# A change to a kernel

A Trainium2 kernel in raw Bass. Each change is traced through the code before it is run; then its result is given, and at the end why.

## The inputs

From the reference program:

~~~python
kernel_name = 'mk_gnn_preln_d1_gnn_r64_00b106'
_drawn_inputs = setup_inputs
def setup_inputs(seed: int=0):
    np.random.seed(seed)
    _w = jnp.asarray
    def _rec_inputs():
        import jax
        import jax.numpy as jnp
        _gk = jax.random.key(seed)
        x = -0.0003713 + 1 * jax.random.normal(jax.random.fold_in(_gk, 1), (100000, 128), jnp.float32)
        src = jax.random.randint(jax.random.fold_in(_gk, 2), (25000,), 0, 100000, jnp.int32)
        dst = jnp.minimum((100000 * jax.random.uniform(jax.random.fold_in(_gk, 3), (25000,)) ** 2.0).astype(jnp.int32), 99999)
        _o = jnp.argsort(dst, stable=True)
        src = src[_o]
        dst = dst[_o]
        return (x, src, dst)
    x, src, dst = _rec_inputs()
    def _L0_gnn_setup():
        import jax, jax.numpy as jnp
        import numpy as np
        N = 100000
        E = 15625
        D_IN = 128
        D_OUT = 128
        key = jax.random.key(seed)
        ks = jax.random.split(key, 6)
        ego_embedding = jax.random.normal(ks[0], (N, D_IN), dtype=jnp.float32)
        norm = jax.random.uniform(ks[1], (N, 1), dtype=jnp.float32)
        src = jax.random.randint(ks[2], (E,), 0, N, dtype=jnp.int32)
        dst = jax.random.randint(ks[3], (E,), 0, N, dtype=jnp.int32)
        s = 1.0 / np.sqrt(D_IN)
        W1 = jax.random.uniform(ks[4], (D_IN, D_OUT), dtype=jnp.float32, minval=-s, maxval=s)
        W2 = jax.random.uniform(ks[5], (D_IN, D_OUT), dtype=jnp.float32, minval=-s, maxval=s)
        return {'ego_embedding': ego_embedding, 'norm': norm, 'src': src, 'dst': dst, 'W1': W1, 'W2': W2}
    _L0_gnn_all = _L0_gnn_setup()
    _L0_gnn_in = {k: v for k, v in _L0_gnn_all.items() if k in ('W1', 'W2')}
    del _L0_gnn_all
    return {'x': x, 'src': src, 'dst': dst, 'L0_gnn_W1': _L0_gnn_in['W1'], 'L0_gnn_W2': _L0_gnn_in['W2']}
def setup_inputs(seed=0):
    import zlib
    import numpy as np
    out = dict(_drawn_inputs(seed))
    spreads = {}
    factors = {'L0_gnn_W2': 3.703}
    for name, (base, spread) in spreads.items():
        noise = np.random.default_rng([zlib.crc32(name.encode()), seed]).standard_normal(out[name].shape)
        drawn = base * np.exp(spread * noise) if base else spread * noise
        out[name] = jnp.asarray(drawn.astype(out[name].dtype))
    for name, factor in factors.items():
        out[name] = (out[name] * factor).astype(out[name].dtype)
    return out
~~~

## The kernel

This version passes the check below. Parts that the changes do not touch are left out, as marked.

~~~python
from contextlib import ExitStack
import numpy as np
import concourse.bass as bass
from concourse import mybir
ALU = mybir.AluOpType
ACT = mybir.ActivationFunctionType
AX = mybir.AxisListType
F32 = mybir.dt.float32
F16 = mybir.dt.float16
BF16 = mybir.dt.bfloat16
I32 = mybir.dt.int32
P = 128
D = 128
EPS = 1e-5
NORM_MIN = 1e-12
SLOPE = 0.2
TD = 16
TE = 4
TS = TD + 2 * TE
NZ = 4
NQ = TD // 4
BUFS = 4
HS = 6
XBUFS = 12
UN = 12
class Step:
    def __init__(self, blk, r):
        self.blk, self.r = blk, r
    def __call__(self, d=0):
        return self.blk * UN + (self.r + d)
    def buf(self, d=0, n=BUFS):
        return (self.r + d) % n
    def dma(self, d=0, per=1, n=BUFS):
        return (self.blk * (UN // n) + ((self.r + d) // n + 1)) * (16 * per)
def gnn_preln_kernel(nc, x, src, dst, W1, W2, out):
    N = x.shape[0]
    E = src.shape[0]
    CH = P * TD
    STEPS = -(-N // CH)
    G = STEPS * TE
    assert G * P >= E and D == x.shape[1]
    LASTP = (N - (STEPS - 1) * CH) // TD
    assert (STEPS - 1) * CH + LASTP * TD == N
    Q = G // 2
    QW = 2 * P
    QF = E // QW
    QR = E - QF * QW
    assert QF == Q - 1 and 0 < QR < QW
    RW = G
    RL = E - (P - 1) * RW
    assert 0 < RL <= RW and 2 * (RW + 1) <= 512
    RX = RW + 1
    BEYOND = 1 << 17
    assert N < BEYOND
    PAD = float(1 << 20)
    AHEAD = 5
    LAG = AHEAD + 3
    STAGED = AHEAD + 2
    LOOPS = (STEPS - 1 - AHEAD) // UN
    srcd = nc.dram_tensor("src_rows", [Q, QW], F32).ap()
    nfd = nc.dram_tensor("same_segment", [Q, QW], BF16).ap()
    GP = G * P
    CW = 4 * P
    padded = nc.dram_tensor("padded_edges", [2, GP], I32).ap()
    sdst = nc.dram_tensor("sorted_dst", [GP + 2, 1], I32).ap()
    ssrc = nc.dram_tensor("sorted_src", [GP + 2, 1], I32).ap()
    flagd = nc.dram_tensor("late_flag", [1, 1], I32).ap()
    lated = nc.dram_tensor("edge_rows", [Q * P, 2 * D], F32).ap()
    with ExitStack() as ctx:
        def sb(name, shape, dt=F32):
            return ctx.enter_context(nc.sbuf_tensor(name, shape, dt))
        def sem(name):
            return ctx.enter_context(nc.semaphore(name))
        def sems(name, n=BUFS):
            return [sem(f"{name}{i}") for i in range(n)]
        ident = sb("ident", [P, P])
        nident = sb("nident", [P, P])
        w1 = sb("w1", [P, D])
        w2 = sb("w2", [P, D])
        eps = sb("eps", [P, 1])
        ones = sb("ones", [1, 1])
        xin = sb("xin", [P, BUFS, TD * D])
        ybuf = sb("ybuf", [P, BUFS, TD * D])
        xo = sb("xo", [P, 2, TD * D])
        ct = sb("ct", [P, 2, 4 * D])
        xs = sb("xs", [P, XBUFS, TE, D])
        xd = sb("xd", [P, XBUFS, TE, D])
        srow = sb("srow", [P, BUFS, TE * P])
        ge = sb("ge", [P, 2, TE * P], F16)
        first = sb("first", [P, 1])
        ftab = sb("ftab", [P, 2, RX], F16)
        edge = sb("edge", [P, 1])
        fcarf = sb("fcarf", [P, 1])
        ecars = sb("ecars", [P, 3])
        ecari = sb("ecari", [P, 2], I32)
        s4 = sb("s4", [P, Q, 2])
        cnt = sb("cnt", [P, TE])
        early = sb("early", [P, TE])
        deg = sb("deg", [P, TE])
        same = sb("same", [P, BUFS, TE * P], BF16)
        hs = sb("hs", [P, 2, TE, D])
        hd = sb("hd", [P, 2, TE, D])
        esum = sb("esum", [P, 2, TE * P])
        agg = sb("agg", [P, 2, TE * P])
        prod = sb("prod", [P, 2, TE * P])
        msg = sb("msg", [P, 2, TE * D])
        ye = sb("ye", [P, BUFS, TE * D])
        oe = sb("oe", [P, BUFS, TE, D])
        bst = sb("bst", [P, 2, TS * 3])
        mean = bst[:, :, 1::3]
        m2 = bst[:, :, 2::3]
        guard = sb("guard", [P, BUFS, TD + TE])
        spread = sb("spread", [P, 2, 2 * TE])
        bia = sb("bia", [P, 2, 2 * TE])
        ss = sb("ss", [P, BUFS, TD + TE])
        d2 = sb("d2", [P, TD + 3 * TE])
        dd = sb("dd", [P, TD + 3 * TE])
        rd = sb("rd", [P, 2, TD + 3 * TE])
        junk = sb("junk", [P, TD + TE, D], BF16)
        cjk = sb("cjk", [P, TE, RW], BF16)
        junk2 = cjk[:].rearrange("p t w -> p (t w)")[:, 0:HS * D].rearrange("p (r f) -> p r f", r=HS)
        idx = sb("idx", [P, STEPS + LAG, 3, 2, 2], I32)
        idl = sb("idl", [P, Q, 2], I32)
        nd = sb("nd", [P, Q, 2])
        stage = sb("stage", [P, XBUFS, 3 * TE], I32)
        lstage = sb("lstage", [P, 2, 2], I32)
        nf16 = sb("nf16", [Q, QW], BF16)
        rowi = sb("rowi", [Q, 2], I32)
        lim = sb("lim", [Q, 1])
        endc = sb("endc", [Q, 7])
        flr = sb("flr", [Q, 1])
        fli = sb("fli", [1, 1], I32)
        ucol = sb("ucol", [Q, 1])
        umax = sb("umax", [1, 1])
        ufli = sb("ufli", [1, 1], I32)
        lrow = sb("lrow", [P, 2, 2 * D])
        nat = xo[0:Q, 1, 0:5 * QW].bitcast(I32).rearrange("q (a w) -> q a w", a=5)
        natf = xo[0:Q, 0, :].rearrange("q (a w) -> q a w", a=8)
        df, nf, nl, cloc, fsm, flf, onesq, ioq = (ye[0:Q, k // 2, k % 2 * QW:(k % 2 + 1) * QW] for k in range(8))
        rows = ybuf[0:1, 0, 0:9 * P].rearrange("o (r p) -> o r p", r=9)
        iotai = oe[:, 0, :, :].rearrange("p t f -> p (t f)")[:, 0:QW].bitcast(I32)
        fdp = xo[:, 1, 5 * QW:5 * QW + 2 * RW].bitcast(I32).rearrange("p (a w) -> p a w", a=2)
        fdd = xo[:, 1, 5 * QW + 2 * RW:5 * QW + 3 * RW].bitcast(I32)
        alike, change = agg[:, 0, 0:P], agg[:, 1, 0:P]
        masks = xin[:, 0, :].rearrange("p (k w) -> p k w", k=4)
        crow, crowf, cjunk, cio = (xin[:, 1, k * CW:(k + 1) * CW] for k in range(4))
        cioi = xin[:, 2, 0:CW].bitcast(I32)
# ... lines 148 to 155 left out
        pt = ctx.enter_context(nc.psum_tensor("pt", [P, 2, 512], F32))
        pu = ctx.enter_context(nc.psum_tensor("pu", [P, 2, 512], F32))
        pe_s = ctx.enter_context(nc.psum_tensor("pe_s", [P, 512], F32))
        pe_d = ctx.enter_context(nc.psum_tensor("pe_d", [P, 512], F32))
        acc = ctx.enter_context(nc.psum_tensor("acc", [P, 512], F32))
        pe_x = ctx.enter_context(nc.psum_tensor("pe_x", [P, 512], F32))
# ... lines 162 to 218 left out
        dg_done = sem("dg_done")
        out_stored = sems("out_stored")
        late_stored = sems("late_stored")
        scattered = sems("scattered")
        s_blank = sem("s_blank")
        s_staged = sem("s_staged")
# ... lines 225 to 246 left out
        rd_ready = sem("rd_ready")
        f_done = sem("f_done")
        z_done = sem("z_done")
        half_done = sem("half_done")
# ... lines 251 to 254 left out
        lstaged = sem("lstaged")
        def steps(eng, do, last):
            for i in range(UN):
                do(Step(0, i), i)
            with eng.Fori(1, LOOPS) as blk:
                for r in range(UN):
                    do(Step(blk, r), None)
            for i in range(LOOPS * UN, last + 1):
                do(Step(LOOPS, i - LOOPS * UN), i)
        def has(i, d):
            return i is None or 0 <= i + d < STEPS
        def whole(n):
            return [(0, n // 16 * 16), (n // 16 * 16, n)] if n % 16 else [(0, n)]
        def chunk(t, s, i, d):
            if i is not None and i + d == STEPS - 1:
                return t[(STEPS - 1) * CH:N, :].rearrange("(p t) f -> p (t f)", t=TD), whole(LASTP)
            return t[bass.ds(s(d) * CH, CH), :].rearrange("(p t) f -> p (t f)", t=TD), whole(P)
        def more(i, d):
            return 16 * (len(whole(LASTP)) - 1) if i is not None and i + d == STEPS - 1 else 0
        def more_out(i, d):
            return 16 * (2 * len(whole(LASTP)) - 1) if i is not None and i + d == STEPS - 1 else 0
        block = ctx.enter_context(nc.Block())
        @block.sync
        def _(sp):
# ... lines 279 to 282 left out
            for row, shift in ((0, 0), (2, 1), (3, None)):
                rows_of = flat(src, 0, QF * QW, QF) if shift is None else flat(dst, shift, QF * QW + shift, QF)
                for lo, hi in whole(QF):
                    sp.dma_start(nat[lo:hi, row, :], rows_of[lo:hi]).then_inc(s_nat, 16)
# ... lines 287 to 303 left out
            def load_srow(s, d):
                sp.dma_start(
                    srow[:, s.buf(d), :],
                    src_flat[bass.ds(s(d) * (TE * P), TE * P)].rearrange("(o w) -> o w", o=1).to_broadcast([P, TE * P]),
                ).then_inc(srow_loaded[s.buf(d)], 16)
# ... lines 309 to 311 left out
            sp.dma_start(flagd, fli[:]).then_inc(s_flag, 16)
            def do(s, i):
                if has(i, 0):
                    if has(i, -4):
                        sp.wait_ge(f_done, s(-3))
                    src_rows, parts = chunk(x, s, i, 0)
                    for half, loaded in enumerate((x_loaded, x_loaded2)):
# ... lines 319 to 329 left out
                if i == STEPS + 3:
                    dst_rows, parts = chunk(out, s, i, -4)
                    for half, done in enumerate((half_done, last_done)):
                        f = slice(half * TD * D // 2, (half + 1) * TD * D // 2)
                        sp.wait_ge(done, 1)
                        for lo, hi in parts:
                            sp.dma_start(dst_rows[lo:hi, f], xo[lo:hi, s.buf(-4, 2), f]
                                         ).then_inc(out_stored[s.buf(-4)], 16)
                    sp.wait_ge(f_done, s(-3))
                elif has(i, -4):
                    sp.wait_ge(f_done, s(-3))
                    dst_rows, parts = chunk(out, s, i, -4)
                    for lo, hi in parts:
                        sp.dma_start(dst_rows[lo:hi], xo[lo:hi, s.buf(-4, 2), :]).then_inc(out_stored[s.buf(-4)], 16)
                if has(i, -4):
                    sp.dma_start(lated[bass.ds(s(-4) * (2 * P), 2 * P), :].rearrange("(h p) w -> p h w", h=2),
                                 oe[:, s.buf(-4), :, :].rearrange("p (h t) f -> p h (t f)", h=2)
                                 ).then_inc(late_stored[s.buf(-4)], 16)
            steps(sp, do, STEPS + 3)
            for b in range(BUFS):
                n = len(range(b, STEPS, BUFS))
                sp.wait_ge(out_stored[b], 16 * n + (more_out(STEPS - 1, 0) if b == (STEPS - 1) % BUFS else 0))
                sp.wait_ge(late_stored[b], 16 * n)
        @block.gpsimd
        def _(pool):
# ... lines 355 to 362 left out
            unsorted = pool.value_load(ufli[:], min_val=0, max_val=1)
            with pool.If(unsorted > 0):
                pool.wait_ge(u_begin, 1)
                for a, row in enumerate((0, 3)):
                    pool.dma_start(padded[a].rearrange("(q w) -> q w", q=Q), nat[:, row, :]).then_inc(u_pad, 16)
                pool.iota(cioi, pattern=[[1, CW]], base=0, channel_multiplier=0)
                pool.iota(place, pattern=[[0, 1]], base=0, channel_multiplier=1)
                pool.memset(guardi, -1).then_inc(u_iota, 1)
                pool.wait_ge(u_pad, 32)
                with nc.allow_non_contiguous_dma(reason="edges to columns, only where dst is out of order"):
                    for a in range(2):
                        for h in range(2):
                            pool.dma_start(ecol[:, h * Q:(h + 1) * Q, 1 + a],
                                           padded[a, h * Q * P:(h + 1) * Q * P].rearrange("(g p) -> p g", p=P)
                                           ).then_inc(u_cols, 16)
                pool.wait_ge(u_iota, 1)
                for at in (0, GP + 1):
                    pool.dma_start(sdst[at:at + 1, :], guardi).then_inc(u_guard, 16)
                def load_chunk(c):
                    pool.dma_start(crowi, padded[0, bass.ds(c * CW, CW)].rearrange("(o w) -> o w", o=1)
                                   .to_broadcast([P, CW])).then_inc(u_row, 16)
                load_chunk(0)
                with pool.Fori(1, GP // CW) as c:
                    pool.wait_ge(u_used, c)
                    load_chunk(c)
                pool.wait_ge(u_rank, 1)
                end_limit = pool.to_reg(GP + 1)
                def stage_group(g, b):
                    pool.tensor_copy(estage[:, b, :], ecol[:, bass.ds(g, 1), :].rearrange("p o c -> p (o c)")
                                     ).then_inc(u_staged, 1)
                def put_group(g, b, first=False, last=False):
                    if not first:
                        pool.wait_ge(u_put, g * 32)
                    pool.wait_ge(u_staged, g + 1)
                    if not last:
                        stage_group(g + 1, 1 - b)
                    for c, to in ((1, sdst), (2, ssrc)):
                        pool.indirect_dma_start(
                            out=to, out_offset=bass.IndirectOffsetOnAxis(ap=estage[:, b, 0:1], axis=0),
                            in_=estage[:, b, c:c + 1], in_offset=None, bounds_check=end_limit, oob_is_err=False,
                        ).then_inc(u_put, 16)
                stage_group(0, 0)
                put_group(0, 0, first=True)
                with pool.Fori(0, G // 2 - 1) as half:
                    put_group(half * 2 + 1, 1)
                    put_group(half * 2 + 2, 0)
                put_group(G - 1, 1, last=True)
                pool.wait_ge(u_put, 32 * G)
                pool.wait_ge(u_guard, 32)
                for row, (rows_of, at) in enumerate(((sdst, 1), (sdst, 0), (sdst, 2), (ssrc, 1))):
                    pool.dma_start(nat[:, row, :], rows_of[at:at + GP, :].rearrange("(q w) o -> q (w o)", q=Q)
                                   ).then_inc(u_back, 16)
                pool.wait_ge(s_fd, 16 * 6)
                for a in range(2):
                    pool.dma_start(fdp[a:P, a, :], sdst[1:1 + (P - a) * RW, :].rearrange("(q w) o -> q (w o)", w=RW)
                                   ).then_inc(u_back, 16)
                pool.dma_start(fdp[0:1, 1, :], sdst[1 + (P - 1) * RW:1 + P * RW, :].rearrange("(q w) o -> q (w o)", w=RW)
                               ).then_inc(u_back, 16)
            row_limit = pool.to_reg(N - 1)
            def gather(to, rows, index, limit, done):
                pool.indirect_dma_start(out=to, out_offset=None, in_=rows,
                                        in_offset=bass.IndirectOffsetOnAxis(ap=index, axis=0),
                                        bounds_check=limit, oob_is_err=False).then_inc(done, 16)
            def scatter(rows, index, done):
                pool.indirect_dma_start(out=out, out_offset=bass.IndirectOffsetOnAxis(ap=index, axis=0),
                                        in_=rows, in_offset=None,
                                        bounds_check=row_limit, oob_is_err=False).then_inc(done, 16)
            def gather_rows(s, i, d):
                b = s.buf(d, XBUFS)
                if has(i, d - XBUFS):
                    pool.wait_ge(relu_done, s(d - XBUFS + 1))
                    pool.wait_ge(f_done, s(d - XBUFS + 1))
                after = d - XBUFS + 1
                if has(i, after):
                    used = s.buf(after, XBUFS)
                    pool.wait_ge(xs_got[used], s.dma(after, TE, XBUFS))
                    pool.wait_ge(xd_got[used], s.dma(after, TE, XBUFS))
                pool.sem_inc(p_gather)
                for k in range(TE):
                    gather(xs[:, b, k, :], x, stage[:, b, k:k + 1], row_limit, xs_got[b])
                for k in range(TE):
                    gather(xd[:, b, k, :], x, stage[:, b, TE + k:TE + k + 1], row_limit, xd_got[b])
            pool.wait_ge(s_staged, 1)
            for i in range(AHEAD):
                gather_rows(Step(0, i), i, 0)
            def do(s, i):
                if i is None or i >= STAGED - AHEAD:
                    pool.wait_ge(staged, s(AHEAD - STAGED + 1))
                if has(i, AHEAD):
                    gather_rows(s, i, AHEAD)
                if has(i, -3):
                    b = s.buf(-3)
                    pool.wait_ge(f_done, s(-2))
                    pool.wait_ge(out_stored[b], s.dma(-3) + more_out(i, -3))
                    if has(i, -4):
                        pool.wait_ge(out_stored[s.buf(-4)], s.dma(-4))
                    if has(i, -6):
                        pool.wait_ge(scattered[s.buf(-6)], s.dma(-6, TE))
                    pool.sem_inc(p_scatter)
                    row = s.buf(AHEAD, XBUFS)
                    for k in range(TE):
                        scatter(oe[:, b, k, :], stage[:, row, 2 * TE + k:2 * TE + k + 1], scattered[b])
            steps(pool, do, STEPS + 2)
            pool.wait_ge(s_flag, 16)
            late = pool.value_load(flagd, min_val=0, max_val=1)
            for b in range(BUFS):
                n = len(range(b, STEPS, BUFS))
                pool.wait_ge(scattered[b], 16 * TE * n)
                pool.wait_ge(out_stored[b], 16 * n + (more_out(STEPS - 1, 0) if b == (STEPS - 1) % BUFS else 0))
                pool.wait_ge(late_stored[b], 16 * n)
            with pool.If(late > 0):
                def bring(q, b):
                    pool.tensor_copy(lstage[:, b, :], idl[:, bass.ds(q, 1), :].rearrange("p o h -> p (o h)")
                                     ).then_inc(lstaged, 1)
                    pool.dma_start(lrow[:, b, :], lated[bass.ds(q * P, P), :]).then_inc(late_got[b], 16)
                def put(q, b, times, first=False, last=False):
                    pool.wait_ge(late_got[b], times * 16 + 16)
                    if not first:
                        pool.wait_ge(late_put, q * 32)
                    pool.wait_ge(lstaged, q + 1)
                    if not last:
                        bring(q + 1, 1 - b)
                    for h in range(2):
                        scatter(lrow[:, b, h * D:(h + 1) * D], lstage[:, b, h:h + 1], late_put)
                bring(0, 0)
                put(0, 0, 0, first=True)
                with pool.Fori(0, Q // 2 - 1) as half:
                    put(half * 2 + 1, 1, half)
                    put(half * 2 + 2, 0, half + 1)
                put(Q - 1, 1, Q // 2 - 1, last=True)
                pool.wait_ge(late_put, 32 * Q)
            pool.nop()
        @block.vector
        def _(dve):
            link = [0]
            def chain(ins):
                link[0] += 1
                ins.then_inc(s_ch, 1)
                dve.wait_ge(s_ch, link[0])
            dve.memset(fdp[:, 0, :], BEYOND)
            dve.memset(fdp[:, 1, :], BEYOND)
            dve.memset(nat[:, 0, :], int(PAD))
            dve.memset(nat[:, 1:3, :], -1)
            dve.memset(nat[:, 3, :], 0).then_inc(s_filled, 1)
            dve.memset(eps[:], EPS)
            dve.memset(ones[:], 1.0)
            dve.memset(rows, 0.0)
            dve.memset(onesq, 1.0)
            dve.memset(guard[:], NORM_MIN * NORM_MIN)
            dve.memset(d2[:], 1.0)
            dve.memset(spread[:], 1.0 / D)
            dve.wait_ge(s_iota, 1)
            dve.tensor_scalar(ioq, iotai[0:Q, :], 1.0, None, ALU.add)
            chain(dve.tensor_scalar(rowi[:, 1:2], rowi[:, 0:1], 1, None, ALU.logical_shift_right))
            dve.tensor_scalar(lim[:], rowi[:, 1:2], float(CH), float(CH - 1), ALU.mult, ALU.add)
            dve.wait_ge(s_ident, 1)
            dve.tensor_scalar(nident[:], ident[:], -1.0, None, ALU.mult).then_inc(s_const, 1)
            dve.wait_ge(s_nat, 16 * (6 + 3 * len(whole(QF))))
            dve.scalar_tensor_tensor(flf, nat[:, 1, :], 0.0, nat[:, 0, :], ALU.add, ALU.is_gt, accum_out=ucol[:]
                                     ).then_inc(s_unsorted, 1)
            def local(chain):
                dve.tensor_copy(natf[:, 0, :], nat[:, 3, :])
                chain(dve.tensor_copy(df, nat[:, 0, :]))
                dve.tensor_scalar(natf[:, 1, :], df, float(N - 1), None, ALU.min)
                chain(dve.tensor_tensor(nf, nat[:, 0, :], nat[:, 1, :], ALU.is_equal))
                dve.tensor_tensor(nl, nat[:, 0, :], nat[:, 2, :], ALU.is_equal)
                dve.tensor_copy(nf16[:], nf)
                chain(dve.tensor_tensor_scan(cloc, nf, onesq, 0.0, ALU.mult, ALU.add))
                dve.tensor_copy(endc[:, 0:1], cloc[:, QW - 1:QW])
                dve.tensor_copy(endc[:, 2:3], nf[:, 0:1])
                dve.scalar_tensor_tensor(endc[:, 1:2], cloc[:, QW - 1:QW], float(QW), nf[:, 0:1],
                                         ALU.is_equal, ALU.mult)
                chain(dve.tensor_tensor(fsm, cloc, ioq, ALU.is_equal))
                chain(dve.tensor_scalar(flf, df, lim[:, 0:1], None, ALU.is_gt))
                chain(dve.tensor_tensor(natf[:, 7, :], flf, nl, ALU.max))
                chain(dve.scalar_tensor_tensor(natf[:, 3, :], natf[:, 7, :], PAD, df, ALU.mult, ALU.add))
                chain(dve.tensor_scalar(natf[:, 7, :], flf, -1.0, 1.0, ALU.mult, ALU.add))
                chain(dve.tensor_tensor(flf, natf[:, 7, :], nl, ALU.max))
                chain(dve.scalar_tensor_tensor(natf[:, 4, :], flf, PAD, df, ALU.mult, ALU.add))
                chain(dve.tensor_scalar(flf, natf[:, 4, :], float(N), None, ALU.is_lt))
                chain(dve.tensor_reduce(endc[:, 4:5], flf, AX.X, ALU.max))
            dve.wait_ge(s_unsorted, 1)
            local(chain)
            dve.wait_ge(s_urow, 1)
            chain(dve.tensor_reduce(umax[:], pe_x[0:1, 0:Q], AX.X, ALU.max))
            dve.tensor_scalar(ufli[:], umax[:], 1.0, None, ALU.min).then_inc(s_uflag, 1)
            dve.wait_ge(s_uflag, 1)
            unsorted = dve.value_load(ufli[:], min_val=0, max_val=1)
            with dve.If(unsorted > 0):
                ulink = [0]
                def uchain(ins, after=0):
                    ulink[0] += 1
                    ins.then_inc(u_ch, 1)
                    dve.wait_ge(u_ch, ulink[0] + after)
# ... lines 557 to 597 left out
            for a in range(3):
                for h in range(2):
                    row = LAG if a == 2 else 0
                    last = dve.tensor_copy(idx[:, row:row + STEPS, a, :, h],
                                           turned[a][:, h * P:h * P + Q].rearrange("p (b q) -> p b q", q=2))
# ... lines 603 to 666 left out
            def count_one(s, d, half, k):
                if k == 0:
                    dve.wait_ge(lk_done, s(d) * 2 + (half + 1))
                one = dve.tensor_scalar(cjk[:, half * 2 + k, :], pe_x[:, k * RX:k * RX + RW],
                                        s4f[:, bass.ds(s(d) * TE + (half * 2 + k), 1)], None,
                                        ALU.is_equal, ALU.add, accum_out=cnt[:, half * 2 + k:half * 2 + k + 1])
                if k == 1:
                    one.then_inc(cnt_done, 1)
            def count_early(s, d, half):
                dve.wait_ge(cnt_done, s(d) * 2 + half + 1)
                two = slice(half * 2, half * 2 + 2)
                dve.tensor_tensor(early[:, two], cjk[:, two, 0], pe_x[:, RW:2 * RX:RX], ALU.mult).then_inc(early_done, 1)
            def degrees(s, d):
                dve.wait_ge(early_done, s(d) * 2 + 2)
                dve.scalar_tensor_tensor(deg[:], cnt[:], 1.0, early[:], ALU.max, ALU.add).then_inc(dg_chain, 1)
            def norms_of(s, d):
                dve.wait_ge(dg_chain, s(d + 1))
                dve.tensor_tensor(spread[:, s.buf(d, 2), 0:TE], deg[:], ndf[:, bass.ds(s(d) * TE, TE)], ALU.mult
                                  ).then_inc(dg_done, 1)
            def edge_spread(s, d):
                dve.wait_ge(dg_done, s(d + 1))
                dve.wait_ge(edge_bn_done, s(d + 1))
                dve.scalar_tensor_tensor(d2[:, TD + TE:TD + 3 * TE], m2[:, s.buf(d, 2), TD:TS], EPS * D,
                                         spread[:, s.buf(d, 2), :], ALU.add, ALU.mult).then_inc(d2_ready, 1)
            def edge_bias(s, d):
                dve.scalar_tensor_tensor(bia[:, s.buf(d, 2), :], mean[:, s.buf(d, 2), TD:TS], -1.0,
                                         rd[:, s.buf(d - 1, 2), TD + TE:TD + 3 * TE], ALU.mult, ALU.mult
                                         ).then_inc(affine_ready, 1)
# ... lines 695 to 706 left out
            def row_pair(s, d, at, rows):
                return dve.bn_stats(bst[:, s.buf(d, 2), at * 3:(at + 2) * 3], rows)
            def stats_dense(s, d, first, last, i=None):
                b = s.buf(d)
                if first == 0:
                    dve.wait_ge(x_loaded[b], s.dma(d) + more(i, d))
                for t in range(first, last, 2):
                    if t == TD // 2:
                        dve.wait_ge(x_loaded2[b], s.dma(d) + more(i, d))
                    pair = row_pair(s, d, t, xin[:, b, t * D:(t + 2) * D].rearrange("p (r f) -> p f r", r=2))
                if last == TD:
                    pair.then_inc(bn_done, 1)
            def stats_edges(s, d, k):
                e = s.buf(d, XBUFS)
                at = k % 2 * 2
                if k == 0:
                    dve.wait_ge(xs_got[e], s.dma(d, TE, XBUFS))
                if k == 2:
                    dve.wait_ge(xd_got[e], s.dma(d, TE, XBUFS))
                rows_in = (xs, xd)[k // 2]
                pair = row_pair(s, d, TD + 2 * k, rows_in[:, e, at:at + 2, :].rearrange("p r f -> p f r"))
                if k == 3:
                    pair.then_inc(edge_bn_done, 1)
            def stats_guard(s, d):
                dve.wait_ge(bn_done, s(d + 1))
                dve.tensor_scalar(guard[:, s.buf(d), 0:TD], m2[:, s.buf(d, 2), 0:TD], NORM_MIN * NORM_MIN / D,
                                  EPS * NORM_MIN * NORM_MIN, ALU.mult, ALU.add)
            def out_edges(s, first, last, done=None):
                b, e = s.buf(-2), s.buf(-2, XBUFS)
                for t in range(first, last):
                    row = dve.scalar_tensor_tensor(oe[:, b, t, :], ye[:, b, t * D:(t + 1) * D],
                                                   rd[:, s.buf(0, 2), TD + t:TD + t + 1],
                                                   xd[:, e, t, :], ALU.mult, ALU.add)
                if done is not None:
                    row.then_inc(done, 1)
            def out_dense(s, first, last, done=None):
                b = s.buf(-2)
                for t in range(first, last):
                    f = slice(t * D, (t + 1) * D)
                    row = dve.scalar_tensor_tensor(xo[:, s.buf(-2, 2), f], ybuf[:, b, f], rd[:, s.buf(0, 2), t:t + 1],
                                                   xin[:, b, f], ALU.mult, ALU.add)
                if done is not None:
                    row.then_inc(done, 1)
            def leaky_quarter(s, q):
                yq = ybuf[:, s.buf(-1), q * 512:(q + 1) * 512]
                done = dve.scalar_tensor_tensor(yq, yq, SLOPE, yq, ALU.mult, ALU.max)
                if q == 3:
                    done.then_inc(y_done, 1)
            def last_squares(s, first, last):
                b = s.buf(-1)
                for t in range(first, last):
                    row = ybuf[:, b, t * D:(t + 1) * D]
                    one = dve.scalar_tensor_tensor(junk2[:, t, :], row, 1.0, row, ALU.mult, ALU.mult,
                                                   accum_out=ss[:, b, t:t + 1])
                return one
# ... lines 762 to 769 left out
            edge_bias(Step(0, 0), 0)
            def do(s, i):
                if has(i, -1):
                    b, h, hp = s.buf(-1), s.buf(-1, 2), s.buf(-2, 2)
                    dve.wait_ge(et_done, s())
                    dve.wait_ge(same_loaded[b], s.dma(-1))
                    if has(i, -3):
                        dve.wait_ge(em_done, s(-2))
# ... lines 778 to 808 left out
                if has(i, -2):
                    dve.wait_ge(ss_done, s(-1))
                    if i is not None and i >= STEPS:
                        dve.wait_ge(dsq_done, i - STEPS + 1)
                    norms = dve.tensor_tensor(d2[:, 0:TD + TE], ss[:, s.buf(-2), :], guard[:, s.buf(-2), :], ALU.max)
# ... lines 814 to 817 left out
                if has(i, -1):
                    leaky_quarter(s, 3)
                if i is not None and i >= STEPS - 1 and has(i, -1):
                    dve.wait_ge(y_done, s())
                    if i >= STEPS:
# ... lines 823 to 837 left out
                if has(i, -2):
                    if has(i, -6):
                        dve.wait_ge(scattered[s.buf(-2)], s.dma(-6, TE))
                        dve.wait_ge(late_stored[s.buf(-2)], s.dma(-6))
                    if has(i, -4):
                        dve.wait_ge(out_stored[s.buf(-4)], s.dma(-4))
                if i == STEPS + 1:
                    b, half = s.buf(-2), TD // 2
# ... lines 846 to 850 left out
                    last.then_inc(last_done, 1)
                    out_edges(s, 0, TE, f_done)
                elif i == STEPS:
                    out_dense(s, 0, 4)
# ... lines 855 to 857 left out
                    out_edges(s, 0, TE)
                    out_dense(s, 4, TD, f_done)
                elif i == STEPS - 1:
                    out_edges(s, 0, TE)
                    out_dense(s, 0, TD, f_done)
                else:
                    if has(i, -2):
# ... lines 865 to 878 left out
                        stats_dense(s, 1, 12, 14, i)
                    if has(i, -2):
                        out_dense(s, 4, 6)
                    if has(i, 1):
                        stats_dense(s, 1, 14, 16, i)
                    if has(i, -2):
                        out_dense(s, 6, 8)
                    if has(i, 1):
                        stats_guard(s, 1)
                    if has(i, -2):
                        out_dense(s, 8, 9)
                    if has(i, 2):
                        count_one(s, 2, 1, 0)
                    if has(i, -2):
                        out_dense(s, 9, 10)
                    if has(i, 2):
                        count_one(s, 2, 1, 1)
                    if has(i, -2):
                        out_dense(s, 10, 11)
                    if has(i, 2):
                        count_early(s, 2, 1)
                    if has(i, -2):
                        out_dense(s, 11, 12)
                    if has(i, 2):
                        degrees(s, 2)
                    if has(i, -2):
                        b, f = s.buf(-2), slice((TD - NZ) * D, TD * D)
                        dve.wait_ge(z_done, s(-1))
                        dve.tensor_tensor(xo[:, s.buf(-2, 2), f], ybuf[:, b, f], xin[:, b, f], ALU.add).then_inc(f_done, 1)
                    if has(i, 2):
                        norms_of(s, 2)
                if has(i, -1) and i != STEPS:
                    mb = msg[:, s.buf(-1, 2), :]
                    dve.wait_ge(msg_done, s())
                    dve.scalar_tensor_tensor(ye[:, s.buf(-1), :], mb, SLOPE, mb, ALU.mult, ALU.max
                                             ).then_inc(ye_done, 1)
            steps(dve, do, STEPS + 1)
        @block.scalar
        def _(act):
            def row_signs(s, d, i=None):
                h = s.buf(d, 2)
                act.wait_ge(srow_loaded[s.buf(d)], s.dma(d))
                if i is None or i + d >= 2:
                    act.wait_ge(lk_done, s(d - 1) * 2)
                act.activation(ge[:, h, :], srow[:, s.buf(d), :], ACT.Sign, bias=edge[:, 0:1]).then_inc(ge_done, 1)
            act.wait_ge(s_first, 1)
            for d in range(3):
                row_signs(Step(0, 0), d, 0)
            act.wait_ge(d2_ready, 1)
            act.activation(dd[:], d2[:], ACT.Sqrt).then_inc(dd_ready, 1)
            def do(s, i):
                def relu_quarter(q):
                    act.wait_ge(t_done, s() * NQ + (q + 1))
                    if q >= 2 or has(i, -1):
                        act.wait_ge(m_done, s() * NQ + (q - 1))
                    act.activation(ct[:, q % 2, :], pt[:, q % 2, :], ACT.Relu).then_inc(t_evac, 1)
                def copy_quarter(q):
                    act.wait_ge(m_done, s() * NQ + (q + 1))
                    act.copy(ybuf[:, s.buf(), q * 512:(q + 1) * 512], pu[:, q % 2, :]).then_inc(u_evac, 1)
                def relu_rows(to, rows, scale, bias):
                    for t in range(TE):
                        last = act.activation(to[:, t, :], rows[:, t, :], ACT.Relu, bias=bias[:, t:t + 1],
                                              scale=scale[:, t:t + 1])
                    return last
                def squares(d, first, last):
                    b = s.buf(d)
                    for t in range(first, last):
                        act.activation(junk[:, t, :], ybuf[:, b, t * D:(t + 1) * D], ACT.Square,
                                       accum_out=sums[:, b, t:t + 1])
                if has(i, 0):
                    relu_quarter(0)
                if has(i, -2) and i != STEPS + 1:
                    squares(-2, 10, 13)
                if has(i, 0):
                    relu_quarter(1)
                if has(i, -2) and i != STEPS + 1:
                    squares(-2, 13, TD)
                if has(i, 0):
                    if has(i, -4):
                        act.wait_ge(f_done, s(-3))
                    copy_quarter(0)
                if has(i, 3):
                    row_signs(s, 3, i)
                if has(i, -2):
                    b = s.buf(-2)
                    act.wait_ge(ye_done, s(-1))
                    for t in range(TE):
                        last = act.activation(junk[:, TD + t, :], ye[:, b, t * D:(t + 1) * D], ACT.Square,
                                              accum_out=sums[:, b, TD + t:TD + t + 1])
                    last.then_inc(sq_done, 1)
                if i is None or i <= STEPS:
                    act.copy(stage[:, s.buf(STAGED, XBUFS), :],
                             idx[:, bass.ds(s(STAGED), 1), :, :, :].rearrange("p o a q h -> p (o a q h)")
                             ).then_inc(staged, 1)
                if has(i, 0):
                    relu_quarter(2)
                if has(i, -2):
                    act.wait_ge(sq_done, s(-1))
                    of = HS if i is not None and i >= STEPS else 0
                    act.copy(ss[:, b, of:TD + TE], sums[:, b, of:TD + TE]).then_inc(ss_done, 1)
                if has(i, 0):
                    e, h, scs = s.buf(0, XBUFS), s.buf(0, 2), rd[:, s.buf(-1, 2), TD + TE:TD + 3 * TE]
                    act.wait_ge(affine_ready, s(1))
                    if has(i, -2):
                        act.wait_ge(et_done, s(-1))
                    relu_rows(hs[:, h], xs[:, e], scs[:, 0:TE], bia[:, h, 0:TE])
                act.wait_ge(d2_ready, s(2))
                act.wait_ge(rd_ready, s(1))
                act.activation(dd[:], d2[:], ACT.Sqrt).then_inc(dd_ready, 1)
                if has(i, 0):
                    copy_quarter(1)
                    relu_quarter(3)
                    relu_rows(hd[:, h], xd[:, e], scs[:, TE:2 * TE], bia[:, h, TE:2 * TE]).then_inc(relu_done, 1)
                if has(i, -1):
                    act.wait_ge(em_done, s())
                    if has(i, -3):
                        act.wait_ge(ye_done, s(-2))
                    act.copy(msg[:, s.buf(-1, 2), :], pe_m[:]).then_inc(msg_done, 1)
                if i is not None and i in (STEPS - 1, STEPS):
                    pass
                elif has(i, -2):
                    act.wait_ge(rd_ready, s(2))
                    for t in range(TD // 2 if i == STEPS + 1 else TD - NZ, TD):
                        row = ybuf[:, s.buf(-2), t * D:(t + 1) * D]
                        last = act.activation(row, row, ACT.Copy, scale=rd[:, s.buf(0, 2), t:t + 1])
                    last.then_inc(z_done, 1)
                late = i is not None and i >= STEPS - 1
                if has(i, -1):
                    act.wait_ge(y_done, s())
                    if not late:
                        squares(-1, 0, 3)
                if has(i, 0):
                    copy_quarter(2)
                if has(i, -1) and not late:
                    squares(-1, 3, 5)
                if has(i, 0):
                    copy_quarter(3)
                if has(i, -1):
                    squares(-1, HS if late else 5, TD if i == STEPS else 10)
            steps(act, do, STEPS + 1)
        @block.tensor
        def _(pe):
            pe.wait_ge(s_const, 1)
            pe.wait_ge(s_unsorted, 1)
            pe.matmul(pe_x[0:1, 0:Q], ucol[:, 0:1], ident[0:Q, 0:Q], start=True, stop=True).then_inc(s_urow, 1)
            pe.wait_ge(s_endc, 1)
            for a, row in enumerate((0, 1, 3, 4)):
                for h in range(2):
                    last = pe.transpose(turned[a][:, h * P:h * P + Q], natf[:, row, h * P:(h + 1) * P], ident[0:Q, 0:Q])
            last.then_inc(s_turn, 1)
            for k, c in enumerate((0, 1, 2, 4)):
                last = pe.matmul(pe_s[0:1, k * P:k * P + Q], endc[:, c:c + 1], ident[0:Q, 0:Q], start=True, stop=True)
            last.then_inc(s_ends, 1)
            pe.wait_ge(s_carryrow, 1)
            pe.matmul(pe_d[0:Q, 0:1], rows[0:1, 4, 0:Q], ones[0:1, 0:1], start=True, stop=True).then_inc(s_carry, 1)
            pe.wait_ge(s_firstc, 1)
            for k in range(2):
                last = pe.matmul(pe_s[0:1, k * P:k * P + Q], endc[:, 5 + k:6 + k], ident[0:Q, 0:Q], start=True, stop=True)
            last.then_inc(s_firsts, 1)
            pe.wait_ge(s_totalrow, 1)
            pe.matmul(pe_d[0:Q, 0:1], rows[0:1, 8, 1:Q + 1], ones[0:1, 0:1], start=True, stop=True).then_inc(s_totals, 1)
            pe.wait_ge(s_natf, 1)
            for h in range(2):
                last = pe.transpose(turned[4][:, h * P:h * P + Q], natf[:, 7, h * P:(h + 1) * P], ident[0:Q, 0:Q])
            last.then_inc(s_turn, 1)
            pe.wait_ge(s_idx, 2)
            pe.wait_ge(s_first, 1)
            pe.matmul(pe_x[:, 0:P], first[:, 0:1].to_broadcast([P, P]), ident[:], start=True, stop=True).then_inc(s_firstrow, 1)
            pe.wait_ge(s_alike, 1)
            pe.matmul(pe_x[:, P:P + 1], change, fcarf[:, 0:1], start=True, stop=True).then_inc(s_early, 1)
            pe.wait_ge(s_ftab, 1)
            pe.wait_ge(s_w, 32)
            def lookup(s, d, half, i=None):
                h = s.buf(d, 2)
                if half == 0:
                    pe.wait_ge(ge_done, s(d + 1))
                if half or i is None or i + d > 0:
                    pe.wait_ge(early_done, s(d) * 2 + half)
                for k in range(2):
                    edges = slice((half * 2 + k) * P, (half * 2 + k + 1) * P)
                    for part in range(2):
                        last = pe.matmul(pe_x[:, k * RX:(k + 1) * RX], ge[:, h, edges], ftab[:, part, :],
                                         start=part == 0, stop=part == 1)
                last.then_inc(lk_done, 1)
            for d in range(2):
                for half in range(2):
                    lookup(Step(0, 0), d, half, 0)
            def do(s, i):
                def turn_quarter(q):
                    if q >= 2 or has(i, -1):
                        pe.wait_ge(t_evac, s() * NQ + (q - 1))
                    for t in range(4):
                        f = slice(t * D, (t + 1) * D)
                        col = q * 4 + t
                        pe.matmul(pt[:, q % 2, f], xin[:, s.buf(), col * D:(col + 1) * D], ident[:],
                                  is_transpose=True, start=True, stop=False)
                        last = pe.matmul(pt[:, q % 2, f], mean[:, s.buf(0, 2), col:col + 1].to_broadcast([P, D]),
                                         nident[:], start=False, stop=True)
                    last.then_inc(t_done, 1)
                def mul_quarter(q):
                    pe.wait_ge(t_evac, s() * NQ + (q + 1))
                    if q >= 2 or has(i, -1):
                        pe.wait_ge(u_evac, s() * NQ + (q - 1))
                    for t in range(4):
                        f = slice(t * D, (t + 1) * D)
                        last = pe.matmul(pu[:, q % 2, f], ct[:, q % 2, f], w1[:], start=True, stop=True)
                    last.then_inc(m_done, 1)
# ... lines 1086 to 1106 left out
                if has(i, 0):
# ... lines 1108 to 1118 left out
                    last.then_inc(et_done, 1)
            steps(pe, do, STEPS)
def kernel(**inputs):
    import concourse.bacc as bacc
# ... lines 1123 to 1125 left out
    for name in ("x", "src", "dst", "L0_gnn_W1", "L0_gnn_W2"):
        a = np.ascontiguousarray(inputs[name])
        arrays[f"in_{name}"] = a
        args.append(nc.dram_tensor(f"in_{name}", a.shape, mybir.dt.from_np(a.dtype), kind="ExternalInput").ap())
    out = nc.dram_tensor("out", arrays["in_x"].shape, F32, kind="ExternalOutput").ap()
# ... lines 1131 to 1134 left out
~~~

## The check

Each version is built for the chip and then run in the instruction-level simulator with its race detector on. The run must end, and the outputs must be finite and agree with the reference within bounds. A version can fail by a data race, a semaphore race, a deadlock, NaN or inf, wrong values, a read of memory that it has not written, or a refusal by the build. The simulator fills memory that was never written with NaN and refuses most reads of bytes that still belong to an earlier tile.

## Change 1, to the kernel above

~~~diff
--- before.py
+++ after.py
@@ -54,7 +54,7 @@
     assert N < BEYOND
     PAD = float(1 << 20)
     AHEAD = 5
-    LAG = AHEAD + 3
+    LAG = AHEAD + 4
     STAGED = AHEAD + 2
     LOOPS = (STEPS - 1 - AHEAD) // UN
     srcd = nc.dram_tensor("src_rows", [Q, QW], F32).ap()
@@ -450,19 +450,19 @@
                     pool.wait_ge(staged, s(AHEAD - STAGED + 1))
                 if has(i, AHEAD):
                     gather_rows(s, i, AHEAD)
-                if has(i, -3):
-                    b = s.buf(-3)
-                    pool.wait_ge(f_done, s(-2))
-                    pool.wait_ge(out_stored[b], s.dma(-3) + more_out(i, -3))
-                    if has(i, -4):
-                        pool.wait_ge(out_stored[s.buf(-4)], s.dma(-4))
-                    if has(i, -6):
-                        pool.wait_ge(scattered[s.buf(-6)], s.dma(-6, TE))
+                if has(i, -4):
+                    b = s.buf(-4)
+                    pool.wait_ge(f_done, s(-3))
+                    pool.wait_ge(out_stored[b], s.dma(-4) + more_out(i, -4))
+                    if has(i, -5):
+                        pool.wait_ge(out_stored[s.buf(-5)], s.dma(-5))
+                    if has(i, -7):
+                        pool.wait_ge(scattered[s.buf(-7)], s.dma(-7, TE))
                     pool.sem_inc(p_scatter)
                     row = s.buf(AHEAD, XBUFS)
                     for k in range(TE):
                         scatter(oe[:, b, k, :], stage[:, row, 2 * TE + k:2 * TE + k + 1], scattered[b])
-            steps(pool, do, STEPS + 2)
+            steps(pool, do, STEPS + 3)
             pool.wait_ge(s_flag, 16)
             late = pool.value_load(flagd, min_val=0, max_val=1)
             for b in range(BUFS):
~~~

### Trace

1. The hunks, in order.
   - `LAG = AHEAD + 4` moves LAG from 8 to 9. It sizes `idx` as `[P, STEPS + LAG, 3, 2, 2]` and sets the row offset of the `a == 2` index plane.
   - The scatter part of the gpsimd `do` moves from distance -3 to -4. It touches the waits on `f_done`, `out_stored` and `scattered`, the `oe` slot, the `p_scatter` increment and the `stage` row.
   - `steps(pool, do, STEPS + 3)` adds one trip to the gpsimd stream.

2. The numbers. N = 100000 and CH = 128 * 16 = 2048, so STEPS = 49. G = 196 and Q = 98. LOOPS = (49 - 1 - 5) // 12 = 3. The function `steps` runs i = 0..11, then `Fori(1, 3)` gives i = 12..35, then the tail runs from 36 to `last`. The gpsimd tail used to end at i = 51 and now ends at i = 52.

3. Does the scatter still use the indices of its own rows? The vector engine writes `idx[:, row:row + STEPS, a, :, h]` with `row = LAG if a == 2 else 0`, so step j's scatter indices sit in idx row j + 9. On gpsimd `row = s.buf(AHEAD, XBUFS)` is the stage slot of idx row i + 5. That row holds scatter step i + 5 - 9 = i - 4, and the data is `oe[:, s.buf(-4)]`. At i = 4 this is idx row 9, step 0, oe slot 0. At i = 30 it is row 35, step 26, slot 2. The pairing agrees, so the new LAG matches the new distance.

4. Size of `idx`: 58 rows instead of 57, 48 bytes per partition more. Rows run 0..57, and the `a == 2` slice 9..57 fits exactly. The growth is small, and no space sum is made here.

5. Does the vector engine now wait on a scatter that is issued too late? At its trip i it waits `scattered[s.buf(-2)]` for `s.dma(-6, TE)`, which is step i - 6. Gpsimd issues step i - 6 at its trip i - 2, where it needs `f_done` of s(-3) = i - 5, meaning vector work through trip i - 4. The gather in that same trip serves rows i + 3 and waits for `f_done` and `relu_done` at i + 3 - 12 + 1 = i - 8. Both lie in the past of vector trip i, so no cycle arises here.

6. Store waits, with j the scattered step. `out_stored[s.buf(-4)]` waits for step j's own store, `out_stored[s.buf(-5)]` for step j - 1, and `scattered[s.buf(-7)]` for step j - 3. These are the same offsets from j as before. Could the store of step j + 4 help to meet the wait for step j? That store needs `f_done` of step j + 4 (for step 48, `half_done`), whose vector trip j + 6 first waits for the scatter of step j, and gpsimd issues that scatter only after passing its own wait. The increments stay apart, so the Trainium skill's DMA page warning about two DMAs in flight on one semaphore does not bite. For j = 48 the wait adds `more_out(i, -4)` at i = 52, where i - 4 = 48, and sync issues that store at its own i = STEPS + 3 = 52. That pairing holds.

7. Is a stage slot overwritten before its scatter has read it? The slot of idx row i + 5 is rewritten with row i + 17 at scalar trip i + 10. That trip has `act.wait_ge(ye_done, s(-1))` ahead of the stage copy, which needs vector trip i + 8 to reach its end. Vector trip i + 8 had waited for scatter step i + 2 on its `oe` slot. Gpsimd issues in queue order, and vector trip i + 2 had waited for the completion of step i - 4. The read is over, which settles the reuse.

8. Who stages the rows that gpsimd uses? The scalar engine does `act.copy(stage[:, s.buf(STAGED, XBUFS), :], idx[:, bass.ds(s(STAGED), 1), ...])` with `.then_inc(staged, 1)`, under `if i is None or i <= STEPS`. With STAGED = 7, trip i fills row i + 7 and makes the count i + 1. Gpsimd does `pool.wait_ge(staged, s(AHEAD - STAGED + 1))`, a wait for i - 1, whenever `i is None or i >= 2`. At i = 2 it waits for 1, and scalar trip 0 staged row 7 = 2 + 5, as needed. At i = 30 it waits for 29, and scalar trip 28 staged row 35. The protocol is exact, with no slack.

9. The same wait on the last trips. Scalar trips with the guard true are 0..49, so `staged` ends at 50. The last scalar trip, i = STEPS + 1 = 50, fails `i <= STEPS` and adds nothing. The old last gpsimd trip, i = 51, waited for 50 and was met. The added trip i = 52 is `Step(3, 16)`; s(-1) = 3 * 12 + 15 = 51. The count stops at 50.

10. Can something else raise `staged` to 51? In the printed lines the scalar copy is the only increment. The prologue has its own semaphore, `s_staged`, which gpsimd waits for separately. The start also fits: the first waited trip asks for 1 and the row it needs is filled by scalar trip 0; an additional early increment would let gpsimd run a row ahead of its staging. Lines 603 to 666 are left out and are not relied on beyond that.

11. The consequence. At i = 52 the wait stands at the head of `do`, outside `has(i, AHEAD)` and `has(i, -4)`, so it runs although no gather remains. Gpsimd stops there. The row it wants is 57, the indices of step 48, which scalar trip 50 would have staged. The scatter of step 48, the final waits on `scattered` and the late part are never reached. Sync can finish: its last waits are for `out_stored` and `late_stored`, neither of which needs gpsimd's last trip. One engine is left waiting for ever.

12. Remaining places. Scalar trips 0 and 1 copy idx rows 7 and 8 with all three planes, and row 8 of plane 2 is now below LAG. What fills the padding rows is in left-out lines, so this cannot be closed from the print; a fill of the whole tensor or one written with LAG would cover it. `p_scatter` still rises once per scattered step before the hang, and no consumer of it is printed.

13. Weighing. The unmet wait `staged` >= 51 against a maximum of 50 is reached on every schedule and depends on no data. The padding of idx row 8 would be met earlier but is only possible, and a fill expressed through LAG is the likelier form. The forecast is a hang of the gpsimd stream in its added last trip.

Verdict before the run: it deadlocks (chance of passing: 3 in 100).

### Result

The version deadlocked.

~~~text
DeadlockException: Deadlock detected!
simulate(): machine quiescent with 5 timeline(s) still parked — deadlock:
  The program has branches, so an instruction said to be still to come may never run.
  Core 0: PL is stuck at I-1747 (EventSemaphore, just before kernel.py:427): staged (Sem203) is 50 and must be >= 51. Everything found on this core that adds to it has run; ACT I-8431 (TensorCopy, kernel.py:970) is the last in program order.
  Core 0: SP is stuck at I-12143 (EventSemaphore): barrier_Pool_Activation_PE_DVE_SP_release (Sem97) is 0 and must be >= 1. PL I-12146 (EventSemaphore) would add 4, but comes 53 instructions after I-1747, where PL is stuck.
  Core 0: DVE is stuck at I-12141 (EventSemaphore, just after kernel.py:737): barrier_Pool_Activation_PE_DVE_SP_release (Sem97) is 0 and must be >= 1. PL I-12146 (EventSemaphore) would add 4, but comes 53 instructions after I-1747, where PL is stuck.
  Core 0: PE is stuck at I-12139 (EventSemaphore, just after kernel.py:1103): barrier_Pool_Activation_PE_DVE_SP_release (Sem97) is 0 and must be >= 1. PL I-12146 (EventSemaphore) would add 4, but comes 53 instructions after I-1747, where PL is stuck.
  Core 0: ACT is stuck at I-12137 (EventSemaphore, just after kernel.py:1003): barrier_Pool_Activation_PE_DVE_SP_release (Sem97) is 0 and must be >= 1. PL I-12146 (EventSemaphore) would add 4, but comes 53 instructions after I-1747, where PL is stuck.
~~~

## Trying a fix

Steps 9 to 11 found this fault. The message's `staged` at 50, with 51 required of PL, is the wait of gpsimd trip 52; the ACT copy at line 970 is the increment that `i <= STEPS` withholds from scalar trip 50, where idx row 57 has to be staged.

~~~diff
--- before.py
+++ after.py
@@ -967,5 +967,5 @@
                                               accum_out=sums[:, b, TD + t:TD + t + 1])
                     last.then_inc(sq_done, 1)
-                if i is None or i <= STEPS:
+                if i is None or i <= STEPS + 1:
                     act.copy(stage[:, s.buf(STAGED, XBUFS), :],
                              idx[:, bass.ds(s(STAGED), 1), :, :, :].rearrange("p o a q h -> p (o a q h)")
~~~

Scalar trip 50 now stages row 57 into stage slot 9 and raises `staged` to 51; gpsimd trip 52 reads slot 9, so count and indices of step 48 both arrive. The slot's last reader, the scatter of step 36, was waited for long before. Row 57 is inside the 58 rows of `idx`. The remaining risk is that planes 0 and 1 of this padding row are filled in left-out lines, likely through LAG. Chance of passing: 90 in 100.

The patched version passed the check.

The run confirms that the count is met and that the stream ends; the patched version was not run on a chip. The patch cures the fault: trip 52 gets both the count and the row it needs, and the change is kept whole. It gives up only the skipped copy of scalar trip 50. The forecast's "likely through LAG" is a guess at left-out lines; the pass shows that reading row 57 did no harm, not how it is filled.

## Why change 1 failed

The deciding rule, that a wait above the largest total of its increments never ends, comes from the code and the message. Before the change the last gpsimd trip asked for exactly the total that the scalar engine's guard allowed, so the guard was sufficient without slack. A chip would hang as well, since no instruction left could raise the semaphore.

The trace in hindsight. Steps 8 to 11 decided it, and their counts hold. Step 7 is one trip low: `ye_done` first rises in vector trip 1, so the wait for s(-1) = i + 9 in scalar trip i + 10 needs vector trip i + 9, which only strengthens its conclusion. Step 11 ends with one engine left waiting, while the message shows all five parked, four of them at the closing barrier behind PL. Its claim that sync can finish its own waits fits the message. Step 10 left the unseen lines aside, and the message settles it. Step 12's doubt about idx row 8 in plane 2 rested on left-out lines. It did not stop the run before the deadlock, and the patched version, which has the same `LAG` and row 8, passes the check.

To carry over. When a consumer stream is given more trips or a longer lag, recount each semaphore it waits on at its last trip against the producer's trip guard, including waits that stand outside the work's own guard.
